# A change to a kernel

A Trainium2 kernel in raw Bass. Each change is traced through the code before it is run; then its result is given, and at the end why.

## The inputs

The reference program's inputs, by name, type and shape:

~~~text
L0_attn_x: float32 [2, 2048, 256]
L0_attn_W_aiv: float32 [256, 3072]
L0_attn_decay_bias: float32 [1024]
L0_attn_W_mix: float32 [1024, 256]
L0_attn_b_mix: float32 [256]
L0_ffn_router_DE: float32 [256, 8]
L0_ffn_w_in_shared_FD: float32 [512, 256]
L0_ffn_w_out_shared_DF: float32 [256, 512]
L0_ffn_w_swiglu_FD: float32 [512, 256]
L0_ffn_w_in_eDF: float32 [8, 256, 512]
L0_ffn_w_swiglu_eDF: float32 [8, 256, 512]
L0_ffn_w_out_eFD: float32 [8, 512, 256]
L0_c: float32 [2, 256]
L0_wmod: float32 [256, 1536]
L1_attn_Wq: float32 [256, 256]
L1_attn_Wk: float32 [64, 256]
L1_attn_Wv: float32 [64, 256]
L1_attn_Wo: float32 [256, 256]
L1_ffn_wqkv: float32 [2, 256, 1536]
L1_ffn_q_scale: float32 [2, 64]
L1_ffn_k_scale: float32 [2, 64]
L1_ffn_wo: float32 [2, 512, 256]
L1_ffn_ln_g: float32 [2, 256]
L1_ffn_ln_b: float32 [2, 256]
L1_ffn_w1: float32 [2, 256, 1364]
L1_ffn_b1: float32 [2, 1364]
L1_ffn_w2: float32 [2, 682, 256]
L1_ffn_b2: float32 [2, 256]
L1_c: float32 [2, 256]
L1_wmod: float32 [256, 1536]
~~~

## The kernel

This version passes the check below. Parts that the changes do not touch are left out, as marked.

~~~python
from contextlib import ExitStack
import numpy as np
import concourse.bass as bass
from concourse import mybir
F32 = mybir.dt.float32
F32R = mybir.dt.float32r
BF16 = mybir.dt.bfloat16
U32 = mybir.dt.uint32
I32 = mybir.dt.int32
ALU = mybir.AluOpType
ACT = mybir.ActivationFunctionType
AX_X = mybir.AxisListType.X
P = 128
D = 256
KD = D // P
NB = 2
SEQ = 2048
TPB = SEQ // P
NT = NB * TPB
BLK = 512
TB = BLK // P
NBLK = SEQ // BLK
EPS = 1e-5
MODS = ("shift_a", "scale_a", "gate_a", "shift_b", "scale_b", "gate_b")
SHIFT_A, SCALE_A, GATE_A, SHIFT_B, SCALE_B, GATE_B = range(6)
LN_SET = "natural_log_exp_and_others"
REC = 1024
NG = REC // P
# ... lines 29 to 31 left out
HALF = BLK // 2
# ... lines 33 to 37 left out
AH = 16
AHD = 16
AKV = 4
AG = AH // AKV
DEPTH = 2
LH = 8
LHD = 64
INNER = LH * LHD
KI = INNER // P
HID = 682
KH = -(-HID // P)
# ... lines 49 to 53 left out
FIRST_UNITS = NB * 4
SS_SCALE = 2.0 ** 20
SS_LOG = float(10 * np.log(2.0))
EXP = 8
FF = 512
KF = FF // P
CHOICES = 2
REGION = NB * SEQ + P
# ... lines 62 to 66 left out
class Pool:
    def __init__(self, nc, ctx, name, sems_until=None):
        self.nc, self.ctx, self.name = nc, ctx, name
        self.sems = []
        self.lifetime = sems_until or ctx
    def sb(self, name, shape, dt=F32):
        return self.ctx.enter_context(self.nc.sbuf_tensor(f"sb_{self.name}_{name}", shape, dt))
    def ps(self, name, shape, dt=F32):
        return self.ctx.enter_context(self.nc.psum_tensor(f"ps_{self.name}_{name}", shape, dt))
    def sem(self, name):
        self.sems.append(self.lifetime.enter_context(self.nc.semaphore(f"{self.name}_{name}")))
        return self.sems[-1]
    def clear_behind(self, pool):
        for sem in self.sems:
            pool.sem_clear(sem)
    def release(self):
        self.lifetime.close()
class BlockNorm:
    def __init__(self, m, keep, halves, scale, shift, banks=1, sems=None):
        self.banks = banks
        self.nc, self.keep, self.halves, self.scale, self.shift = m.nc, keep, halves, scale, shift
# ... lines 88 to 99 left out
    def normalise(self, dve, it, j=None):
        self.statistics(dve, it, j)
        for b in range(NB):
            self.scale_rows(dve, it, b, j)
    def statistics(self, dve, it, j=None):
        nc = self.nc
        j = it if j is None else j
        for b in range(NB):
            for t in range(TB):
                parts = self.halves(b, t, j)
                for k, part in enumerate(parts):
                    i = nc.vector.bn_stats(self.stats[:, b, t, k], part)
            i.then_inc(self.s_st, 1)
        dve.wait_ge(self.s_st, it * NB + NB)
        nc.vector.memset(self.settle[:], 0.0)
        for b in range(NB):
            for t in range(TB):
                i = nc.vector.bn_aggr(self.mv[:, b, t], self.stats[:, b, t, 0:len(self.halves(b, t, j))])
            i.then_inc(self.s_mv, 1)
# ... lines 119 to 129 left out
    def scale_rows(self, dve, it, b, j=None, ahead=False):
        nc = self.nc
        j = it if j is None else j
        dve.wait_ge(self.s_rstd, it * NB + b + 1)
        dve.wait_ge(self.s_mv, it * NB + b + 1)
        nc.vector.scalar_tensor_tensor(out=self.nmr[:, b], in0=self.mv[:, b, :, 0], scalar=-1.0,
                                       in1=self.rstd[:, b], op0=ALU.mult, op1=ALU.mult).then_inc(self.s_nmr, 1)
        dve.wait_ge(self.s_nmr, it * NB + b + 1)
        if ahead:
            dve.wait_ge(self.s_tr, ((it - 1) * NB + b + 1) * KD)
        for t in range(TB):
            parts = self.halves(b, t, j)
            w = D // len(parts)
            for k, part in enumerate(parts):
                i = nc.vector.tensor_scalar(self.xn[b][:, t, k * w:(k + 1) * w], part, self.rstd[:, b, t:t + 1],
                                            self.nmr[:, b, t:t + 1], ALU.mult, ALU.add)
        i.then_inc(self.s_xn, 1)
    def inverse_deviation(self, act, it):
        nc = self.nc
        for b in range(NB):
            act.wait_ge(self.s_mv, it * NB + b + 1)
            nc.scalar.activation(self.lnv[:, b], self.mv[:, b, :, 1], ACT.Ln,
                                 bias=self.keep["eps"][:, 0:1]).then_inc(self.s_ln, 1)
            act.wait_ge(self.s_ln, it * NB + b + 1)
            nc.scalar.activation(self.rstd[:, b], self.lnv[:, b], ACT.Exp, scale=-0.5).then_inc(self.s_rstd, 1)
    def turn(self, pe, it, b, k, bank, first=False):
# ... lines 156 to 180 left out
def gated_recurrence(nc, a, keep):
    x, modf, ident = keep["x"], keep["modf"], keep["ident"]
    XPARTS = ((0, 1), (1, 2), (2, 4), (4, 8))
    with ExitStack() as ctx:
# ... lines 185 to 189 left out
        rows = m.sb("rows", [NB, 4, D])
# ... lines 191 to 196 left out
        gate = m.sb("gate", [P, KD * NB])
        gbias = m.sb("gbias", [P, KD * NB])
        oT = m.sb("oT", [P, KD, HALF])
# ... lines 200 to 227 left out
        pso = m.ps("pso", [P, KD, HALF])
        pst = m.ps("pst", [P, BLK])
        s_w, s_wm, s_bm = m.sem("w_in"), m.sem("wmix_in"), m.sem("bmix_in")
        (s_init, s_gated, s_st, s_mv, s_ln, s_rstd, s_nmr, s_xn, s_tr, s_hT, s_oT, s_back) = (
            m.sem(n) for n in "init gated stats mv lnv rstd nmr xn tr hT oT back".split())
        (s_p, s_v, s_e, s_ec, s_u, s_l, s_lu, s_a, s_te, s_cum, s_rv, s_q, s_q2, s_ez, s_wt) = (
            m.sem(n) for n in "p v e ec u l lu a tend cum rv q q2 ez wt".split())
        s_tab, s_old, s_state, s_new, s_inc, s_mix, s_x = (
            m.sem(n) for n in "tables old state new inc mix xadd".split())
# ... lines 237 to 243 left out
        GROUPS = NB * NBLK
        US = GROUPS * NG
        TABLES = 6
        GUARDS = 4
# ... lines 248 to 252 left out
        with nc.Block() as block:
# ... lines 254 to 303 left out
            def _(act):
# ... lines 305 to 372 left out
                for s in range(US):
# ... lines 374 to 385 left out
                    if s >= NG + 6 and (s - NG - 6) % 4 == 0:
# ... lines 387 to 392 stand in the diff
            def _(dve):
                def statistics(G):
                    for n, (lo, hi) in enumerate(XPARTS):
                        if G == lo:
                            dve.wait_ge(s_xin[n], 16)
                    for t in range(TB):
                        i = nc.vector.bn_stats(stats[:, t], x[:, G * TB + t])
                    i.then_inc(s_st, 1)
                def columns(l, first, params):
                    done = 2 * l + first // SHIFT_B
# ... lines 403 to 408 left out
                def guard(l, q, part):
                    done = (l + part) * (GUARDS + 1)
# ... lines 411 to 435 left out
                def scale_rows(G):
                    dve.wait_ge(s_rstd, G + 1)
                    dve.wait_ge(s_mv, G + 1)
                    nc.vector.scalar_tensor_tensor(out=nmr[:], in0=mv[:, :, 0], scalar=-1.0, in1=rstd[:],
                                                   op0=ALU.mult, op1=ALU.mult).then_inc(s_nmr, 1)
                    dve.wait_ge(s_nmr, G + 1)
                    if G:
                        dve.wait_ge(s_tr, G * KD)
                    for t in range(TB):
                        i = nc.vector.tensor_scalar(xn[:, t], x[:, G * TB + t], rstd[:, t:t + 1], nmr[:, t:t + 1],
                                                    ALU.mult, ALU.add)
                    i.then_inc(s_xn, 1)
# ... lines 448 to 574 left out
                for s in range(US + CPB):
# ... lines 576 to 603 left out
                    if s < US and G + 1 < GROUPS:
# ... lines 605 to 608 left out
                        if g == 2:
                            scale_rows(G + 1)
# ... lines 611 to 616 stand in the diff
            @block.tensor
# ... lines 618 to 719 left out
        soft = {name: keep["soft"].sem(name) for name in ("before_in", "sorted")}
        t = {
            "w_in": m.sb("w_in", [P, EXP + 1, KD, FF]),
# ... lines 723 to 733 left out
def route_tokens(nc, a, keep, t):
    x, modf, ident = keep["x"], keep["modf"], keep["ident"]
    w_in, w_sw = t["w_in"], t["w_sw"]
    TI = NB * TB
    UF = NB * KF
# ... lines 739 to 747 stand in the diff
        w_out = m.sb("w_out", [P, KF, D])
# ... lines 749 to 753 left out
        before = m.sb("before", [P, P], BF16)
# ... lines 755 to 765 left out
        rows = m.sb("rows", [P, NBLK, TI, 2])
        gate = m.sb("gate", [P, TI, 2])
        gated = m.sb("gated", [P, TI, 2, D])
        act_f = m.sb("act_f", [P, 2, BLK])
        hid = m.sb("hid", [P, 2, KF, BLK])
# ... lines 771 to 783 left out
        pso = m.ps("pso", [P, TB, D])
# ... lines 785 to 794 left out
        with nc.Block() as block:
# ... lines 796 to 810 left out
            def _(pool):
# ... lines 812 to 814 left out
                for it in range(NBLK):
# ... lines 816 to 827 left out
                    for n in range(TI):
                        for c in range(2):
                            pool.indirect_dma_start(t["sorted"], bass.IndirectOffsetOnAxis(ap=rowu[:, n, c:c + 1], axis=0),
                                                    gated[:, n, c], None).then_inc(s_sorted, 16)
                    pool.wait_ge(s_settle, it + 1)
                    if it + 1 < NBLK:
                        for b in range(NB):
                            pool.wait_ge(s_og, it * NB + b + 1)
                            xt = x[:, it * TB + b * TPB:it * TB + b * TPB + TB]
# ... lines 837 to 844 stand in the diff
                    act.wait_ge(s_top, it + 1)
                    nc.scalar.activation(gate[:], top[:, :, 0:2], ACT.Exp, scale=-1.0).then_inc(s_es, 1)
                    for q in range(UF):
                        n = it * UF + q
                        act.wait_ge(s_pair, n + 1)
                        if q >= 2:
                            act.wait_ge(s_hid, n - 1)
# ... lines 852 to 855 left out
                        if ahead and q == UF - 1:
                            for b in range(NB):
                                for k in range(KD):
                                    norm.affine_chunk(act, it + 1, b, k, pst[:])
                for it in range(NBLK):
# ... lines 861 to 867 stand in the diff
                n_table = [0]
# ... lines 869 to 947 left out
                        nc.vector.tensor_tensor(og[:, b], pso[:], keep["gates"][:, 0, b:b + 1].broadcast_to([P, TB, D]),
                                                ALU.mult).then_inc(s_og, 1)
# ... lines 950 to 1042 left out
                    def down(b):
                        pe.wait_ge(s_hid, it * UF + (b + 1) * KF)
                        if b:
                            pe.wait_ge(s_og, it * NB + b)
                        for f in range(KF):
                            if ahead and b:
                                norm.turn(pe, it + 1, f // KD, f % KD, pst[:])
                            for n in range(TB):
                                i = nc.tensor.matmul(pso[:, n], hid[:, b, f, n * P:(n + 1) * P], w_out[:, f],
                                                     start=(f == 0 and n % 2 == 0), stop=(f == KF - 1 and n % 2 == 1),
                                                     skip_group_check=True)
                        i.then_inc(s_out, 1)
# ... lines 1055 to 1067 left out
def run_experts(nc, a, keep, t):
    w_in, w_sw, ident = t["w_in"], t["w_sw"], keep["ident"]
    FIRST, UNROLL = 5, 4
    with ExitStack() as ctx:
        m = Pool(nc, ctx, "exp", sems_until=keep["whole"])
        w_out = m.sb("w_out", [P, EXP + 1, KF, D])
        rows = m.sb("rows", [P, UNROLL, D])
        xT = m.sb("xT", [P, 2, KD, P])
        act_f = m.sb("act_f", [P, 2, FF])
        hid = m.sb("hid", [P, 2, FF])
# ... lines 1078 to 1080 left out
        ps = m.ps("ps", [P, 2, 2, FF])
        psh = m.ps("psh", [P, FF])
# ... lines 1083 to 1089 stand in the diff
            for n in range(1, FIRST):
                step(0, n)
# ... lines 1092 to 1095 left out
            for n in range(FIRST + rounds * UNROLL, XBLOCKS):
                step(0, n)
# ... lines 1098 to 1104 stand in the diff
                    row = sp.value_load(t["block_row"][0:1, bass.ds(base + k, 1)], min_val=0, max_val=LAST_ROW)
                    sp.dma_start(rows[:, k % UNROLL], t["sorted"][bass.ds(row, P)]).then_inc(s_in[k % UNROLL], 16)
                def store(base, k):
# ... lines 1108 to 1116 stand in the diff
                        load(base, k + 3)
# ... lines 1118 to 1165 left out
            def _(pe):
# ... lines 1167 to 1187 left out
                def down(base, k):
                    e = pe.value_load(t["block_expert"][0:1, bass.ds(base + k, 1)], min_val=0, max_val=EXP)
                    pe.wait_ge(s_hidT, base + k + 1)
                    if k:
                        pe.wait_ge(s_res, base + k)
                    else:
                        pe.wait_ge(s_wo, 16 * (EXP + 1))
                    for f in range(KF):
                        i = nc.tensor.matmul(pso[:, 0:D], hidT[:, k % 2, f * P:(f + 1) * P],
                                             w_out[:, bass.ds(e, 1), f].rearrange("p a f -> p (a f)"),
                                             start=(f == 0), stop=(f == KF - 1))
                    i.then_inc(s_out, 1)
# ... lines 1200 to 1203 left out
                def step(base, k):
# ... lines 1205 to 1208 left out
                    down(base, k - 1)
                pipeline(pe, step)
# ... lines 1211 to 1216 stand in the diff
    RINGS = 3
    TOKENS = 4
    QKV = D + 2 * AKV * AHD
    PLAIN, TURNED = 3, 3
    PARTS = 12
    FIRST_ROWS = 3
    GOT = 4
    with ExitStack() as ctx:
# ... lines 1225 to 1235 left out
        wo = m.sb("wo", [P, AG // 2, D])
        wog = m.sb("wog", [P, NB, AG // 2, D])
        kT = m.sb("kT", [P, NT, P])
# ... lines 1239 to 1244 left out
        raw = m.sb("raw", [P, AG * P])
# ... lines 1246 to 1248 left out
        sums = m.sb("sums", [P, AG * P])
        oT = m.sb("oT", [P, AG, P])
# ... lines 1251 to 1258 left out
        pso = m.ps("pso", [P, 512])
        psm = m.ps("psm", [P, 512])
        (s_w, s_pad, s_wog, s_sum, s_gated, s_in, s_st, s_mv, s_ln, s_rstd, s_nmr, s_xn, s_tr, s_hT, s_proj, s_qtok, s_ktok, s_qp, s_q, s_kp,
         s_k, s_v, s_zero, s_s, s_top, s_tt, s_qm, s_sT, s_e, s_cut, s_pv, s_raw, s_moved, s_logs, s_inv, s_oT, s_packed, s_out, s_x) = (
            m.sem(n) for n in ("w_in pad gated_wo sum gated in stats mv lnv rstd nmr xn tr hT proj qtok ktok qp q kp k v zero scores top topT "
                               "qm scoresT exp cut pv raw sums_moved logs inv oT oT_packed out xadd").split())
        s_lst, s_lmv, s_lln, s_lrstd, s_lnmr, s_lxn, s_lym = (
# ... lines 1266 to 1271 stand in the diff
            return u // TPB, u % TPB
# ... lines 1273 to 1285 left out
        with nc.Block() as block:
            @block.sync
            def _(sp):
                sp.dma_start(wqkv[:], a["att_wqkv"].rearrange("(k p) n -> p k n", p=P)).then_inc(s_w, 16)
                sp.dma_start(wo[:], a["att_wo"].rearrange("(g p) n -> p g n", p=P)).then_inc(s_w, 16)
                sp.dma_start(around[:], a["win_around"]).then_inc(s_w, 16)
# ... lines 1292 to 1294 left out
                def move_sums(u):
# ... lines 1296 to 1306 stand in the diff
                for u in range(NT + 1):
# ... lines 1308 to 1327 left out
                    nc.gpsimd.tensor_tensor(total[:, u % 2], total[:, u % 2], keep["gates"][:, 0, b], ALU.mult
                                            ).then_inc(s_gated, 1)
# ... lines 1330 to 1369 left out
            def _(act):
# ... lines 1371 to 1377 left out
                def normalise(u):
                    act.wait_ge(s_nmr, u + 1)
                    if u >= 2:
                        act.wait_ge(s_tr, u - 1)
                    nc.scalar.activation(xn[:, u % 2], x[:, u], ACT.Identity, scale=rstd[:, u % 2:u % 2 + 1],
                                         bias=nmr[:, u % 2:u % 2 + 1]).then_inc(s_xn, 1)
# ... lines 1384 to 1416 left out
                def copy_output(u):
                    act.wait_ge(s_pv, groups_before(u + 1))
                    if u:
# ... lines 1420 to 1425 stand in the diff
                        act.wait_ge(s_oT, u)
                    nc.scalar.activation(inverse[:], sums[:], ACT.Ln).then_inc(s_logs, 1)
                def invert_sums(u):
                    act.wait_ge(s_logs, u + 1)
                    nc.scalar.activation(inverse[:], inverse[:], ACT.Exp, scale=-1.0).then_inc(s_inv, 1)
                def step(s):
                    for k in range(SLOTS_PER_UNIT):
# ... lines 1433 to 1436 left out
                        if k == 1 and s + 2 < NT:
# ... lines 1438 to 1443 stand in the diff
                            copy_queries(s + 2)
# ... lines 1445 to 1452 left out
                        if k == 6 and s == NT:
# ... lines 1454 to 1459 stand in the diff
                    act.wait_ge(s_lln, 1)
# ... lines 1461 to 1471 left out
            def _(dve):
                def statistics(u):
                    dve.wait_ge(s_in, u + 1)
                    nc.vector.bn_stats(stats[:, u % 2], x[:, u]).then_inc(s_st, 1)
                    dve.wait_ge(s_st, u + 1)
                    if u >= 2:
                        dve.wait_ge(s_ln, u - 1)
                    nc.vector.bn_aggr(mv[:, u % 2], stats[:, u % 2]).then_inc(s_mv, 1)
# ... lines 1480 to 1486 left out
                    nc.vector.tensor_tensor(total[:, u % 2], total[:, u % 2], keep["gates"][:, 0, b], ALU.mult
                                            ).then_inc(s_gated, 1)
# ... lines 1489 to 1508 left out
                def maxima(u, k):
# ... lines 1510 to 1513 left out
                    first, pair = 0 if where(u)[1] else P, n // 2
                    if pair >= 2:
                        dve.wait_ge(s_top, 2 * (pair - 1))
                    for j in range(2):
# ... lines 1518 to 1523 stand in the diff
                        dve.wait_ge(s_out, u)
                    nc.vector.tensor_tensor(oT[:].rearrange("p g n -> p (g n)"), raw[:], inverse[:], ALU.mult).then_inc(s_oT, 1)
                def add_output(u):
                    dve.wait_ge(s_out, u + 1)
                    nc.vector.tensor_tensor(x[:, u], psm[:, 0:D], x[:, u], ALU.add).then_inc(s_x, 1)
                def step(s):
                    for k in range(SLOTS_PER_UNIT):
                        if k == 4 and s + 2 < NT:
                            copy_key_tokens(s + 2)
                        if k == 7 and s + 2 < NT:
# ... lines 1534 to 1539 stand in the diff
                            divide(s - 3)
                        if k == 1 and s + 3 < NT:
                            statistics(s + 3)
# ... lines 1543 to 1564 left out
                nc.vector.memset(ktok[:], 0.0).then_inc(s_pad, 1)
                nc.vector.memset(qtok[:], 0.0).then_inc(s_pad, 1)
                nc.vector.memset(v[:, :, :, 1], 1.0).then_inc(s_pad, 1)
                nc.vector.memset(sums[:], 1.0).then_inc(s_pad, 1)
                dve.wait_ge(s_pad, 4)
                nc.vector.memset(ktok[:, :, :, AHD:AHD + 1], -1.0).then_inc(s_pad, 1)
# ... lines 1571 to 1580 stand in the diff
            @block.tensor
            def _(pe):
# ... lines 1583 to 1650 left out
                def values(u, n):
# ... lines 1652 to 1659 left out
                    for p in range(AKV):
                        c = (p + 2) % 4
                        rows = slice(c * 32, (c + 1) * 32)
# ... lines 1663 to 1665 left out
                    i.then_inc(s_pv, 1)
# ... lines 1667 to 1672 stand in the diff
                    elif u + 2 < NT:
                        pe.wait_ge(s_qm, u + 3)
                    else:
                        pe.wait_ge(s_x, u)
# ... lines 1677 to 1679 left out
                def step(s):
                    for k in range(SLOTS_PER_UNIT):
# ... lines 1682 to 1707 left out
                        if k == 7 and 0 <= s - 1 < NT:
# ... lines 1709 to 1715 stand in the diff
    w, wo, scl, angles, mask, identb = (S[n] for n in ("w", "wo", "scl", "angles", "mask", "identb"))
    L, sem = layer, S["loc"]
    TILES = TPB * NB
    F = L * TILES
    with ExitStack() as ctx:
# ... lines 1721 to 1737 left out
        kT = m.sb("kT", [P, NB, KI, 2, P])
# ... lines 1739 to 1746 left out
        oT = m.sb("oT", [P, INNER])
        psa = m.ps("psa", [P, 3, 512])
        psw = m.ps("psw", [P, 2, 2, 512])
        pso = m.ps("pso", [P, 512])
        s_angles = [sem[f"angles_in{n}"] for n in range(RING)]
        s_carry, s_xs0, norm, I0 = sem["carry"], sem["shifted_first"], S["norm"], L * NBLK
        (s_w, s_k8, s_masks, s_pad, s_st, s_mv, s_ln, s_rstd, s_nmr, s_xn, s_ym, s_in, s_tab, s_hTp, s_hT, s_q,
         s_k, s_v, s_vcp, s_t1, s_t2, s_krot, s_krope, s_rope, s_sq, s_ss, s_ssm, s_lnss, s_rn, s_sc8, s_ksc) = (
            sem[n] for n in ("w_in", "scale_in", "masks_in", "pad", "stats", "mv", "lnv", "rstd", "nmr", "xn", "ymul", "in",
                             "tab", "hTp", "hT", "q", "k", "v", "vcp", "t1", "t2", "krot", "krope", "rope", "sq", "ss", "ssm",
                             "lnss", "rn", "sc8", "ksc"))
# ... lines 1758 to 1769 left out
        with nc.Block() as block:
# ... lines 1771 to 1790 left out
            def _(pool):
# ... lines 1792 to 1813 left out
                def spread_sums(i):
# ... lines 1815 to 1817 left out
                        pool.wait_ge(s_riTp, F + i)
# ... lines 1819 to 1829 stand in the diff
                    if i + 1 < TILES:
# ... lines 1831 to 1837 left out
            def _(act):
# ... lines 1839 to 1846 left out
                def normalise(i):
                    j, b, tile = at(i)
                    n = i - LEAD
                    act.wait_ge(s_nmr, n + 1)
                    if n >= 2:
                        act.wait_ge(s_ym, n - 1)
                    nc.scalar.activation(xn[:, n % 2], x[:, tile], ACT.Identity, scale=rstd[:, n % 2:n % 2 + 1],
                                         bias=nmr[:, n % 2:n % 2 + 1]).then_inc(s_xn, 1)
# ... lines 1855 to 1894 left out
                def copy_sums(i):
# ... lines 1896 to 1902 stand in the diff
                inverse_norms(0)
# ... lines 1904 to 1933 left out
                def statistics(i):
                    j, b, tile = at(i)
                    n = i - LEAD
                    nc.vector.bn_stats(stats[:, n % 2], x[:, tile]).then_inc(s_st, 1)
                    dve.wait_ge(s_st, n + 1)
                    if n >= 2:
                        dve.wait_ge(s_ln, n - 1)
                    nc.vector.bn_aggr(mv[:, n % 2], stats[:, n % 2]).then_inc(s_mv, 1)
# ... lines 1942 to 2064 left out
            def _(pe):
# ... lines 2066 to 2095 left out
                def masks(i):
# ... lines 2097 to 2100 left out
                    for hf in range(2):
                        for i2 in range(2):
                            nc.tensor.matmul(psw[:, hf, i2].rearrange("p (h n) -> p h n", h=2), identb[:],
                                             mask[:, form:form + 1].broadcast_to([P, 2, 2 * P]),
                                             start=True, stop=False, skip_group_check=True)
                def scores(i):
# ... lines 2107 to 2112 stand in the diff
                                hh, r = hf * 4 + h * 2 + i2, i2 * LHD
                                t = nc.tensor.matmul(psw[:, hf, i2, h * 256:(h + 1) * 256], qT[r:r + LHD, b, hh // 2],
                                                     kT[r:r + LHD, b, hh // 2].rearrange("p s n -> p (s n)"), start=False,
# ... lines 2116 to 2187 left out
    sem = S["loc"]
    sp.dma_start(S["w"][:], a["wqkv"][layer].rearrange("(k p) n -> p k n", p=P)).then_inc(sem["w_in"], 16)
    sp.dma_start(S["wo"][:], a["loc_wo"][layer].rearrange("(k p) n -> p k n", p=P)).then_inc(sem["w_in"], 16)
    sp.dma_start(S["scl"][:], a["qk_scale"][layer:layer + 1].broadcast_to([P, 2, LHD])).then_inc(sem["scale_in"], 16)
def load_mlp_weights(sp, a, S, layer):
    full, s_w = (KH - 1) * P, S["mlp"]["w_in"]
# ... lines 2194 to 2198 left out
def gated_mlp(nc, a, keep, S, layer):
    L, x, y, xs_b, sem = layer, keep["x"], S["y"], S["xs_b"], S["mlp"]
    w1, w2, b2, col = (S[n] for n in ("w1", "w2", "b2", "col"))
    LAST = L == DEPTH - 1
    with ExitStack() as ctx:
        m = Pool(nc, ctx, f"mlp{layer}")
        norm = S["norm"]
        norm.hold(m, 1)
        hT = norm.hT
        gl = m.sb("gl", [P, 2, BLK])
        hid = m.sb("hid", [P, 2, KH, BLK])
        ps = m.ps("ps", [P, 2, 2, BLK])
# ... lines 2211 to 2223 stand in the diff
            @block.sync
            def _(sp):
                tail = y[:, NB * TPB - 1, P:D]
                sp.dma_start(xs_b[1:P, NB - 1, TPB - 1], tail[0:P - 1]).then_inc(s_xs, 16)
                sp.dma_start(xs_b[0:1, NB - 1, TPB], tail[P - 1:P]).then_inc(s_xs, 16)
                if not LAST:
# ... lines 2230 to 2245 stand in the diff
                        nc.gpsimd.tensor_tensor(yt, x[:, tiles(n)], yt, ALU.add).then_inc(s_fin, 1)
            @block.scalar
            def _(act):
# ... lines 2249 to 2255 left out
                for j in range(NBLK):
                    it, ahead = I0 + j, j + 1 < NBLK
# ... lines 2258 to 2276 left out
            def _(dve):
# ... lines 2278 to 2286 stand in the diff
                for j in range(NBLK):
                    it, ahead = I0 + j, j + 1 < NBLK
                    for q in range(UF):
                        n, f, b = it * UF + q, q % KH, q // KH
                        M = P if f < KH - 1 else HTAIL
                        dve.wait_ge(s_gl, n + 1)
                        c = 2 * KD + f
                        nc.vector.scalar_tensor_tensor(out=hid[0:M, b, f], in0=ps[0:M, q % 2, 0], scalar=col[0:M, c:c + 1],
                                                       in1=gl[0:M, q % 2], op0=ALU.add, op1=ALU.mult).then_inc(s_hid, 1)
                        if LAST and j and q == 1:
                            gate(j * NB - 1)
                        if ahead and q == STATS:
# ... lines 2299 to 2313 stand in the diff
                    for k in range(KD):
                        norm.turn(pe, it, b, k, pst[:, k])
                pe.wait_ge(s_w, (L + 1) * 80)
                for j in range(NBLK):
                    it, ahead = I0 + j, j + 1 < NBLK
                    def up(q):
# ... lines 2320 to 2323 left out
                        if q >= 2:
                            pe.wait_ge(s_hid, n - 1)
# ... lines 2326 to 2328 left out
                        for i2, k in turns:
                            at = i2 * HIGH if f == KH - 1 else 0
# ... lines 2331 to 2347 stand in the diff
                            turn(I0, 1)
                        if q == KH + 1:
# ... lines 2350 to 2355 left out
def attention_buffers(nc, ctx, keep):
    m = Pool(nc, ctx, "stk")
    S = {
# ... lines 2359 to 2364 left out
        "wo": m.sb("wo", [P, KI, D]),
# ... lines 2366 to 2372 left out
def mlp_buffers(keep, S):
    m = S["pool"]
    y = S["y"] = m.sb("y", [P, NT, D])
    xs_b = S["xs_b"] = m.sb("xs_b", [P, NB, TPB + 1, P])
    S["w1"] = m.sb("w1", [P, KD, 2 * HID])
# ... lines 2378 to 2384 stand in the diff
    S["norm"].hold(m, 0)
# ... lines 2386 to 2393 left out
        s_o = m.sem("stored")
# ... lines 2395 to 2399 left out
def build_program(nc, a, stages=(1, 2, 3, 4)):
    with ExitStack() as ctx:
        m = Pool(nc, ctx, "keep")
        keep = {
            "x": m.sb("x", [P, NT, D]),
            "ident": m.sb("ident", [P, P]),
            "modf": m.sb("modf", [P, 2, 6, KD * NB]),
            "gates": m.sb("gates", [P, 3, NB, D]),
# ... lines 2408 to 2412 left out
            "mod_rows": nc.dram_tensor("mod_rows", [DEPTH, NB, ROWS], F32).ap(),
            "results": nc.dram_tensor("expert_results", [XBLOCKS * P, D], F32).ap(),
            "sorted": nc.dram_tensor("sorted_tokens", [(EXP + 1) * REGION, D], F32).ap(),
# ... lines 2416 to 2421 left out
        with nc.Block() as block:
            @block.vector
            def _(dve):
                nc.vector.memset(keep["eps"][:], EPS).then_inc(s_c, 1)
                nc.vector.memset(keep["one"][:], 1.0).then_inc(s_c, 1)
                nc.vector.memset(keep["u_log"][:], U_LOG).then_inc(s_c, 1)
# ... lines 2428 to 2436 stand in the diff
                experts(nc, a, keep)
        if 3 in stages:
            S = attention_buffers(nc, ctx, keep)
# ... lines 2440 to 2465 left out
    wo = np.asarray(inputs["L1_attn_Wo"]).T.reshape(AKV, 2, AG // 2, AHD, D)
# ... lines 2467 to 2479 left out
        part = np.zeros((DEPTH, KH * P), np.float32)
# ... lines 2481 to 2489 left out
    before = np.where(key >= q, 0, far)
    after = np.where(key <= q, 0, far)
# ... lines 2492 to 2520 left out
~~~

## The check

Each version is built for the chip and then run in the instruction-level simulator with its race detector on. The run must end, and the outputs must be finite and agree with the reference within bounds. A version can fail by a data race, a semaphore race, a deadlock, NaN or inf, wrong values, a read of memory that it has not written, or a refusal by the build. The simulator fills memory that was never written with NaN and refuses most reads of bytes that still belong to an earlier tile.

## Change 1, to the kernel above

~~~diff
--- before.py
+++ after.py
@@ -387,6 +387,7 @@
                         mixed((s - NG - 6) // 4)
                 chunk_decays(US - 1)
                 copy_rows(1)
+                keep["route_norm"].inverse_deviation(act, 0)
                 for n in range((US - NG - 6 + 3) // 4, 2 * GROUPS):
                     mixed(n)
             @block.vector
@@ -611,6 +612,8 @@
                     if s < US:
                         floors(s)
                 columns(1, SHIFT_A, 2)
+                dve.wait_ge(s_x, 2 * (NBLK + 1))
+                keep["route_norm"].statistics(dve, 0)
                 add_half(2 * GROUPS - 2)
                 guarded_rows(1)
                 add_half(2 * GROUPS - 1)
@@ -739,9 +742,7 @@
     with ExitStack() as ctx:
         m = Pool(nc, ctx, "route", sems_until=ExitStack())
         t["route"] = m
-        norm = BlockNorm(m, keep, lambda b, t, it: [x[:, bass.ds(it * TB + b * TPB + t, 1)]],
-                         lambda b, k: modf[:, 0, SCALE_B, NB * k + b:NB * k + b + 1],
-                         lambda b, k: modf[:, 0, SHIFT_B, NB * k + b:NB * k + b + 1])
+        norm = keep["route_norm"]
         for b in range(NB):
             norm.hold(m, b)
         hT = norm.hT
@@ -837,8 +838,6 @@
                             nc.gpsimd.tensor_tensor(xt, xt, og[:, b], ALU.add).then_inc(s_x, 1)
             @block.scalar
             def _(act):
-                nc.scalar.preload_act_table_set(LN_SET)
-                norm.inverse_deviation(act, 0)
                 norm.affine(act, 0, lambda b, k: ps[:, b, k])
                 def step(it, ahead):
                     nc.scalar.preload_act_table_set(LN_SET)
@@ -861,7 +860,8 @@
                     step(it, it + 1 < NBLK)
             @block.vector
             def _(dve):
-                norm.normalise(dve, 0)
+                for b in range(NB):
+                    norm.scale_rows(dve, 0, b)
                 nc.vector.memset(ones[:], 1.0).then_inc(s_ones, 1)
                 dve.wait_ge(s_w, 16 * 5)
                 nc.vector.tensor_copy(run[:], region[:]).then_inc(s_run, 1)
@@ -1083,7 +1083,7 @@
         pso = m.ps("pso", [P, 512])
         s_turned, s_xT, s_mid, s_sw, s_silu, s_hid, s_hturned, s_hidT, s_out, s_res = (
             m.sem(n) for n in "turned xT mid sw silu hid hturned hidT out res".split())
-        s_wo = m.sem("w_out_in")
+        s_wo = keep["soft"].sem("w_out_in")
         s_in = [m.sem(f"rows_in{n}") for n in range(UNROLL)]
         s_st = [m.sem(f"stored{n}") for n in range(UNROLL)]
         def pipeline(eng, step):
@@ -1098,7 +1098,11 @@
         with nc.Block() as block:
             @block.gpsimd
             def _(pool):
+                for e in range(EXP + 1):
+                    src = a["L0_ffn_w_out_eFD"][e] if e < EXP else a["shared_out"]
+                    pool.dma_start(w_out[:, e], src.rearrange("(k p) d -> p k d", p=P)).then_inc(s_wo, 16)
                 t["route"].clear_behind(pool)
+                keep["layer0"].clear_behind(pool)
             @block.sync
             def _(sp):
                 def load(base, k):
@@ -1108,9 +1112,6 @@
                     sp.dma_start(t["results"][bass.ds((base + k) * P, P)], res[:, k % UNROLL]).then_inc(s_st[k % UNROLL], 16)
                 for n in range(UNROLL):
                     load(0, n)
-                for e in range(EXP + 1):
-                    src = a["L0_ffn_w_out_eFD"][e] if e < EXP else a["shared_out"]
-                    sp.dma_start(w_out[:, e], src.rearrange("(k p) d -> p k d", p=P)).then_inc(s_wo, 16)
                 def step(base, k):
                     if not (isinstance(base, int) and k + 3 >= XBLOCKS):
                         sp.wait_ge(s_turned, base + k)
@@ -1211,6 +1212,7 @@
                 turn_hidden(0, XBLOCKS - 1)
                 down(0, XBLOCKS - 1)
     t["route"].release()
+    keep["layer0"].release()
 def windowed_attention(nc, a, keep, S):
     x, modf, ident, row, results = keep["x"], keep["modf"], keep["ident"], keep["row"], keep["results"]
     SC = float(AHD) ** -0.5
@@ -1266,6 +1268,8 @@
             m.sem(f"lead_{n}") for n in "stats mv ln rstd nmr xn ymul".split())
         s_got = [keep["soft"].sem(f"win_got{n}") for n in range(GOT)]
         SLOTS_PER_UNIT = AH // 2
+        def lanes(u, queue):
+            return range(AKV) if u < NT - 1 else range(queue * 2, queue * 2 + 2)
         def lead_tile(i):
             return i // NB + i % NB * TPB
         def where(u):
@@ -1296,11 +1300,11 @@
                     sp.wait_ge(s_raw, u + 1)
                     if u:
                         sp.wait_ge(s_logs, u)
-                    for c in range(AKV):
+                    for c in lanes(u, 0):
                         sp.dma_start(sums[c * 32:c * 32 + AHD], raw[c * 32 + AHD:c * 32 + 32]).then_inc(s_moved, 16)
                 def pack_output(u):
                     sp.wait_ge(s_oT, u + 1)
-                    for c in range(AKV):
+                    for c in lanes(u, 0):
                         sp.dma_start(oT[c * 32 + AHD:c * 32 + 32, 0:AG // 2], oT[c * 32:c * 32 + AHD, AG // 2:AG]
                                      ).then_inc(s_packed, 16)
                 sp.wait_ge(s_pad, 5)
@@ -1420,6 +1424,15 @@
                         act.wait_ge(s_moved, u * AKV * 16)
                         act.wait_ge(s_oT, u)
                     nc.scalar.copy(raw[:], pso[:]).then_inc(s_raw, 1)
+                def move_last_sums():
+                    act.wait_ge(s_raw, NT)
+                    for c in lanes(NT - 1, 1):
+                        act.dma_start(sums[c * 32:c * 32 + AHD], raw[c * 32 + AHD:c * 32 + 32]).then_inc(s_moved, 16)
+                def pack_last_output():
+                    act.wait_ge(s_oT, NT)
+                    for c in lanes(NT - 1, 1):
+                        act.dma_start(oT[c * 32 + AHD:c * 32 + 32, 0:AG // 2], oT[c * 32:c * 32 + AHD, AG // 2:AG]
+                                      ).then_inc(s_packed, 16)
                 def log_sums(u):
                     act.wait_ge(s_moved, (u + 1) * AKV * 16)
                     if u:
@@ -1438,6 +1451,9 @@
                             modulate(s + 2)
                         if k == 3 and 0 <= s - 2 < NT:
                             copy_output(s - 2)
+                        if k == 3 and s - 2 == NT - 1:
+                            act.wait_ge(s_logs, NT - 1)
+                            move_last_sums()
                         if k == 4 and s + 2 < NT:
                             copy_tokens(s + 2)
                         if k == 6 and s + 2 < NT:
@@ -1454,6 +1470,8 @@
                             lead_deviation()
                         if k == 2 and s == NT + 1:
                             lead_rows()
+                        if k == 7 and s == NT + 1:
+                            pack_last_output()
                 def lead_deviation():
                     act.wait_ge(s_lmv, 1)
                     nc.scalar.activation(lead_lnv[:], lead_mv[:, :, 1], ACT.Ln, bias=keep["eps"][:, 0:1]).then_inc(s_lln, 1)
@@ -1518,6 +1536,10 @@
                         nc.vector.tensor_tensor_reduce(masked[:, pair % 2, j, 0:keys], pss[:, (n + j) % PLAIN, 0:keys],
                                                        around[:, first:first + keys], 1.0, -3e38, ALU.add, ALU.max,
                                                        qtok[:, u % TOKENS, g, c + j, AHD:AHD + 1]).then_inc(s_top, 1)
+                def gate_output_weights(b):
+                    dve.wait_ge(s_w, 48)
+                    nc.vector.tensor_tensor(wog[:, b], wo[:], keep["gates"][:, 1, b:b + 1].broadcast_to([P, AG // 2, D]),
+                                            ALU.mult).then_inc(s_wog, 1)
                 def divide(u):
                     dve.wait_ge(s_inv, u + 1)
                     if u:
@@ -1534,6 +1556,8 @@
                             copy_keys(s + 2)
                         if k == 5 and s == -2:
                             combine(2)
+                        if k == 6 and s < 0:
+                            gate_output_weights(s + 2)
                         if 0 <= s < NT:
                             maxima(s, k)
                         if k == 0 and 0 <= s - 3 < NT:
@@ -1571,10 +1595,6 @@
                 combine(0)
                 statistics(0)
                 offsets(0)
-                dve.wait_ge(s_w, 48)
-                for b in range(NB):
-                    nc.vector.tensor_tensor(wog[:, b], wo[:], keep["gates"][:, 1, b:b + 1].broadcast_to([P, AG // 2, D]),
-                                            ALU.mult).then_inc(s_wog, 1)
                 combine(1)
                 dve.wait_ge(s_pad, 5)
                 steps(step)
@@ -1667,6 +1687,7 @@
                 def project_out(u):
                     b, _ = where(u)
                     pe.wait_ge(s_packed, (u + 1) * AKV * 16)
+                    pe.wait_ge(s_wog, 2)
                     if u + 5 < NT:
                         pe.wait_ge(s_qtok, u + 6)
                         pe.wait_ge(s_v, u + 6)
@@ -1709,7 +1730,6 @@
                             values(s - 1, 1)
                 pe.wait_ge(s_w, 48)
                 pe.wait_ge(s_pad, 5)
-                pe.wait_ge(s_wog, 2)
                 steps(step)
 def local_attention(nc, a, keep, S, layer):
     ident, x, y, xs_b = keep["ident"], keep["x"], S["y"], S["xs_b"]
@@ -1819,11 +1839,11 @@
                     nc.gpsimd.tensor_tensor(rotated(spread[:]), ri[:, b].unsqueeze(2).broadcast_to([P, LH, LHD]),
                                             keep["one"][:].unsqueeze(1).broadcast_to([P, LH, LHD]), ALU.mult
                                             ).then_inc(s_spread, 1)
-                nc.gpsimd.memset(v[:, :, 1], 0.0).then_inc(s_pad, 1)
-                nc.gpsimd.memset(kT[:, :, :, 1], 0.0).then_inc(s_pad, 1)
                 nc.gpsimd.memset(hT[:, :, 1, 0:1], 0.0).then_inc(s_pad, 1)
                 pool.wait_ge(s_k8, (L + 1) * 16)
                 tables(0)
+                nc.gpsimd.memset(v[:, :, 1], 0.0).then_inc(s_pad, 1)
+                nc.gpsimd.memset(kT[:, :, :, 1], 0.0).then_inc(s_pad, 1)
                 add_queries(0)
                 tables(1)
                 for i in range(TILES):
@@ -1896,7 +1916,7 @@
                     act.wait_ge(s_riTp, F + i + 1)
                     nc.scalar.copy(oT[:], psw[:, 0, 0]).then_inc(s_riT, 1)
                 nc.scalar.preload_act_table_set(LN_SET)
-                act.wait_ge(s_pad, (L + 1) * 3)
+                act.wait_ge(s_pad, L * 3 + 1)
                 copy_input(0)
                 squares(0)
                 copy_values(0)
@@ -2107,6 +2127,8 @@
                     j, b, _ = at(i)
                     pe.wait_ge(s_qT, F + i + 1)
                     pe.wait_ge(s_kT, F + i + 1)
+                    if i == 0:
+                        pe.wait_ge(s_pad, (L + 1) * 3)
                     for hf in range(2):
                         for h in range(2):
                             for i2 in range(2):
@@ -2211,13 +2233,16 @@
         pso = m.ps("pso", [P, TB, D])
         pst = m.ps("pst", [P, KD, BLK])
         s_xs = S["loc"]["shifted"]
-        s_w, s_pair, s_gl, s_hid, s_out, s_yo, s_y, s_gate, s_fin, s_store = (
-            sem[n] for n in ("w_in", "pair", "gelu", "hid", "out", "yo", "y", "gated", "final", "stored"))
+        s_w, s_pair, s_gl, s_hid, s_out, s_yo, s_y, s_gate, s_fin, s_store, s_late = (
+            sem[n] for n in ("w_in", "pair", "gelu", "hid", "out", "yo", "y", "gated", "final", "stored", "late"))
         UF = NB * KH
         STATS = 3
         TURN = KH + 2
         I0 = L * NBLK
         BLOCKS = NBLK * NB
+        def late_rows(h):
+            first = tiles(BLOCKS - 1).start + h * (TB // 2)
+            return slice(first, first + TB // 2)
         def tiles(n):
             return slice(n // NB * TB + n % NB * TPB, n // NB * TB + n % NB * TPB + TB)
         with nc.Block() as block:
@@ -2230,16 +2255,27 @@
                     load_attention_weights(sp, a, S, L + 1)
                 else:
                     out = a["y"].rearrange("(t p) d -> p t d", p=P)
-                    for n in range(BLOCKS):
+                    for n in range(BLOCKS - 1):
                         sp.wait_ge(s_fin, n + 1)
                         sp.dma_start(out[:, tiles(n)], y[:, tiles(n)]).then_inc(s_store, 16)
-                    sp.wait_ge(s_store, 16 * BLOCKS)
+                    for h in range(2):
+                        sp.wait_ge(s_fin, BLOCKS + h)
+                        sp.dma_start(out[:, late_rows(h)], y[:, late_rows(h)]).then_inc(s_store, 16)
+                    sp.wait_ge(s_store, 16 * (BLOCKS + 1))
             @block.gpsimd
             def _(pool):
                 pool.wait_ge(s_w, (L + 1) * 80)
-                for n in range(BLOCKS):
+                late = y[:, tiles(BLOCKS - 1)]
+                nc.gpsimd.tensor_tensor(late, late, b2[:].broadcast_to([P, TB, D]), ALU.add).then_inc(s_late, 1)
+                if LAST:
+                    pool.wait_ge(s_late, L + 1)
+                    nc.gpsimd.tensor_tensor(late, late, keep["gates"][:, 2, NB - 1:NB].broadcast_to([P, TB, D]), ALU.mult
+                                            ).then_inc(s_late, 1)
+                    pool.wait_ge(s_late, L + 2)
+                    nc.gpsimd.tensor_tensor(late, x[:, tiles(BLOCKS - 1)], late, ALU.add).then_inc(s_late, 1)
+                for n in range(BLOCKS - 1):
                     yt = y[:, tiles(n)]
-                    pool.wait_ge(s_yo, L * BLOCKS + n + 1)
+                    pool.wait_ge(s_yo, L * (BLOCKS + 1) + n + 1)
                     nc.gpsimd.tensor_tensor(yt, yt, b2[:].broadcast_to([P, TB, D]), ALU.add).then_inc(s_y, 1)
                     if LAST:
                         pool.wait_ge(s_gate, n + 1)
@@ -2278,9 +2314,23 @@
                 def gate(n):
                     b = n % NB
                     yt = y[:, tiles(n)]
-                    dve.wait_ge(s_y, L * BLOCKS + n + 1)
+                    dve.wait_ge(s_y, L * (BLOCKS - 1) + n + 1)
                     nc.vector.tensor_tensor(yt, yt, keep["gates"][:, 2, b:b + 1].broadcast_to([P, TB, D]),
                                             ALU.mult).then_inc(s_gate, 1)
+                def finish():
+                    dve.wait_ge(s_late, 4 if LAST else 1)
+                    done = L * (BLOCKS + 1) + BLOCKS - 1
+                    for h in range(2):
+                        part = pso[:, 2 * h:2 * h + 2]
+                        dve.wait_ge(s_out, done + h + 1)
+                        if LAST:
+                            g = gl[:, h].rearrange("p (t d) -> p t d", d=D)
+                            nc.vector.tensor_tensor(g, part, keep["gates"][:, 2, NB - 1:NB].broadcast_to([P, TB // 2, D]),
+                                                    ALU.mult).then_inc(s_yo, 1)
+                            dve.wait_ge(s_yo, done + h + 1)
+                            nc.vector.tensor_tensor(y[:, late_rows(h)], g, y[:, late_rows(h)], ALU.add).then_inc(s_fin, 1)
+                        else:
+                            nc.vector.tensor_tensor(y[:, late_rows(h)], part, y[:, late_rows(h)], ALU.add).then_inc(s_yo, 1)
                 dve.wait_ge(s_w, (L + 1) * 80)
                 dve.wait_ge(s_xs, (L + 1) * (TPB * NB - FIRST_UNITS) * 32)
                 norm.scale_rows(dve, I0, 1, 0)
@@ -2299,15 +2349,17 @@
                             norm.statistics(dve, it + 1, j + 1)
                         if ahead and q in (STATS + 2, STATS + 3):
                             norm.scale_rows(dve, it + 1, q - STATS - 2, j + 1, ahead=True)
-                        if q == KH + 3 or q == UF - 1:
+                        if q == UF - 1 and not ahead:
+                            if LAST:
+                                gate(j * NB)
+                            finish()
+                        elif q == KH + 3 or q == UF - 1:
                             bb = 0 if q == KH + 3 else 1
-                            dve.wait_ge(s_out, it * NB + bb + 1)
+                            dve.wait_ge(s_out, L * (BLOCKS + 1) + j * NB + bb + 1)
                             yt = y[:, j * TB + bb * TPB:j * TB + bb * TPB + TB]
                             nc.vector.tensor_tensor(yt, pso[:], yt, ALU.add).then_inc(s_yo, 1)
-                        if LAST and q == UF - 2:
+                        if LAST and q == UF - 2 and ahead:
                             gate(j * NB)
-                if LAST:
-                    gate(BLOCKS - 1)
             @block.tensor
             def _(pe):
                 def turn(it, b):
@@ -2331,17 +2383,23 @@
                             i = nc.tensor.matmul(ps[at:at + M, q % 2, i2], w1[:, k, i2 * HID + f * P:i2 * HID + f * P + M],
                                                  hT[b][:, k], start=(k == 0), stop=(k == KD - 1), skip_group_check=True)
                         i.then_inc(s_pair, 1)
-                    def down(b):
-                        pe.wait_ge(s_hid, it * UF + (b + 1) * KH)
-                        if j or b:
-                            pe.wait_ge(s_yo, it * NB + b)
+                    def products(b, rows):
                         for f in range(KH):
                             M = P if f < KH - 1 else HTAIL
-                            for t in range(TB):
+                            for t in rows:
                                 i = nc.tensor.matmul(pso[:, t], hid[0:M, b, f, t * P:(t + 1) * P], w2[0:M, f],
                                                      start=(f == 0 and t % 2 == 0), stop=(f == KH - 1 and t % 2 == 1),
                                                      skip_group_check=True)
                         i.then_inc(s_out, 1)
+                    def down(b):
+                        pe.wait_ge(s_hid, it * UF + (b + 1) * KH)
+                        if j or b:
+                            pe.wait_ge(s_yo, L * (BLOCKS + 1) + j * NB + b)
+                        if ahead or not b:
+                            products(b, range(TB))
+                        else:
+                            for h in range(2):
+                                products(b, range(2 * h, 2 * h + 2))
                     for q in range(UF):
                         up(q)
                         if j == 0 and q == 1:
@@ -2378,7 +2436,7 @@
     S["w2"] = m.sb("w2", [P, KH, D])
     S["b2"] = m.sb("b2", [P, 1, D])
     col = S["col"] = m.sb("col", [P, 2 * KD + 2 * KH])
-    S["mlp"] = {name: m.sem(f"mlp_{name}") for name in "w_in pair gelu hid out yo y gated final stored".split()}
+    S["mlp"] = {name: m.sem(f"mlp_{name}") for name in "w_in pair gelu hid out yo y gated final stored late".split()}
     sems = {name: m.sem(f"mlp_norm_{name}") for name in "stats mv lnv rstd nmr xn tr hT".split()}
     S["norm"] = BlockNorm(m, keep, lambda b, t, j: [y[:, j * TB + b * TPB + t, 0:P], xs_b[:, b, j * TB + t]],
                           lambda b, k: col[:, k:k + 1], lambda b, k: col[:, KD + k:KD + k + 1], banks=KD, sems=sems)
@@ -2428,9 +2486,12 @@
                 nc.vector.memset(keep["ss_log"][:], SS_LOG).then_inc(s_c, 1)
                 dve.wait_ge(s_c, 4)
         with ExitStack() as layer0:
-            early = Pool(nc, layer0, "layer0")
+            early = keep["layer0"] = Pool(nc, layer0, "layer0", sems_until=ExitStack())
             keep["moe_scale_row"] = early.sb("moe_scale_row", [P, NB, D])
             keep["moe_shift_row"] = early.sb("moe_shift_row", [P, NB, D])
+            keep["route_norm"] = BlockNorm(early, keep, lambda b, t, it: [keep["x"][:, it * TB + b * TPB + t]],
+                                           lambda b, k: keep["modf"][:, 0, SCALE_B, NB * k + b:NB * k + b + 1],
+                                           lambda b, k: keep["modf"][:, 0, SHIFT_B, NB * k + b:NB * k + b + 1])
             if 1 in stages:
                 gated_recurrence(nc, a, keep)
             if 2 in stages:
~~~

### Trace

1. Hunks in order.
- Recurrence, scalar: `inverse_deviation(act, 0)` goes before the tail `mixed(n)`.
- Recurrence, vector: a wait on `s_x` for 10, then `statistics(dve, 0)`.
- Route: `norm` becomes `keep["route_norm"]`. Its own first statistics, table preload and deviation go, and of `norm.normalise(dve, 0)` only `scale_rows` is left.
- Experts: `w_out` loads move from sync to gpsimd, `s_wo` becomes a soft semaphore, and `layer0` semaphores are cleared and released.
- Window attention: the last unit's moves of `sums` and `oT` split over two queues, the `wog` products move into steps, and PE's `s_wog` wait moves.
- Local attention: two pad memsets come later, the scalar wait becomes `L * 3 + 1`, and `scores(0)` waits for all pads.
- MLP: the last block is split into two halves. `s_late` is new, `y[:, tiles(7)]` gets its bias (and gate and x) early on gpsimd, and `s_out`, `s_yo` and `s_y` are recounted.
- Build: `route_norm` is made in the `layer0` pool.

2. Is x final for the early statistics? NB = 2, NBLK = 4, TB = 4, TPB = 16. Block 0 reads tiles 0..3 and 16..19, which are groups 0 and 4. The wait is 2*(4+1) = 10 halves, which covers groups 0..4. Later halves touch tiles 20 and up. This closes on `dve.wait_ge(s_x, 2 * (NBLK + 1))`. The new part `[keep["x"][:, it * TB + b * TPB + t]]` is [P, D] and matches `self.xn[b][:, t, ...]`.

3. Can scalar and vector block each other there? Scalar's loop calls `mixed` at s = 14, 18, ..., 62, so n = 0..12. The tail starts at (64-8-6+3)//4 = 13. `inverse_deviation` waits for `s_mv`, which needs the vector statistics. Those follow the vector loop, while of the halves only `add_half(14)` and `add_half(15)` come after them. If `add_half(13)` is in the loop and waits on the result of `mixed(13)`, a cycle exists. The bodies of `mixed` and `add_half`, and the loop's calls, are left out. This remains an open deadlock risk that the printed lines do not settle.

4. Route and experts. `scale_rows(dve, 0, b)` waits for `s_rstd` and `s_mv` at b+1, both raised in the earlier block. Its `s_nmr` starts fresh. The `w_out` loads give 9*16 = 144 on `s_wo`, and PE waits `16 * (EXP + 1)` = 144. Only full completion passes that count, as the Trainium skill page on DMA requires. The layer0 semaphores have their users in blocks already past; the clear is on gpsimd inside the expert block, with no printed user there.

5. Window attention, u = 31. Sync takes lanes 0 and 1, scalar takes 2 and 3. Together they add 64 to `s_moved`, and `log_sums(31)` waits for 32*64, the full total. The source is ready by `act.wait_ge(s_raw, NT)` and old readers of `sums` are done by `act.wait_ge(s_logs, NT - 1)`. `pack_last_output` waits for `s_oT` 32 at s = 33, k = 7. `divide(31)` is at vector s = 34 and needs `invert_sums(31)`, whose call is not printed. The `wog` products run at s = -2 and -1, k = 6, and `project_out` waits for 2. This holds as far as it is printed.

6. Local pads. The first memset is now hT's, so scalar's `L * 3 + 1` names that one. Slot 1 of `kT` and `v` is zeroed later, and `scores(0)` waits for `(L + 1) * 3` before reading it. When the first writer of slot 1 comes is left out.

7. MLP counts. PE increments `s_out` seven times for blocks 0..6 and twice for block 7, so 9 per layer = BLOCKS + 1. `s_yo` is 7 from plain adds and 2 from `finish` in each layer, also 9. `s_y` is 7 per layer. For L = 0 `s_late` ends at 1. For L = 1 it goes to 2, is waited as L+1 = 2, then 3, waited as L+2 = 3, then 4, and `finish` waits for 4. `s_fin` goes 7, 8, 9, and sync waits 8 and 9. Stores total 9*16. All agree.

8. MLP banks and shapes. `pso` is [P, 4, 256] fp32, 4 KiB, two banks. `products(b, range(2*h, 2*h+2))` starts on t = 0 or t = 2, each bank's first matmul, so the halves are in separate banks. `finish` reads half 0 while PE may write half 1, in another bank. `gl[:, h]` is 512 elements, viewed as 2 by 256. That closes.

9. Who else reads `y[:, tiles(7)]`? `tiles(7)` = 7//2*4 + 16 = 28, so slice 28..31. The norm is built with `lambda b, t, j: [y[:, j * TB + b * TPB + t, 0:P], xs_b[:, b, j * TB + t]]`. For j = 3, b = 1 that is y tiles 28..31, columns 0..127. So these are inputs of the last block's normalisation as well as the residual.

10. When are they read? At j = 2, q = STATS = 3, vector runs `norm.statistics(dve, it + 1, j + 1)`. At q = 6 it runs `scale_rows(..., 1, j + 1, ahead=True)`, which reads the same y again.

11. When does gpsimd write them? It waits only for `pool.wait_ge(s_w, (L + 1) * 80)`, the weights, and then runs `tensor_tensor(late, late, b2..., ALU.add)` over all 256 columns of tiles 28..31. Before the change, the write of block n waited for `s_yo` n+1, which is raised after PE has consumed that block's normalised rows. The new write has no such wait. Vector in turn waits for `s_late` only inside `finish`, at the end.

12. Can another chain order the two? Vector's path to the statistics has `s_w`, `s_xs`, `s_gl` and `s_out` waits, none raised by gpsimd in the printed lines, and the gpsimd body between its first wait and the write is printed in full. The Trainium skill's architecture page says engines run independently unless a semaphore stands between them. Hence the write and the `bn_stats` reads race. On the likely schedule the bias, and in layer 1 gate and x too, land first, so the values would also be wrong.

13. A second reader is sync's `tail = y[:, NB * TPB - 1, P:D]`. It is tile 31, columns 128..255, copied by DMA into `xs_b` at the start of the block. Gpsimd writes those bytes with no wait on `s_xs`. This is another unordered pair.

14. Weighing. The MLP race on `y` tiles 28..31 follows from printed lines alone and holds on every schedule, since no edge exists. Wrong values would follow from it. The cycle of step 3 would come earlier in the program, but rests on left-out bodies. The forecast is that the race detector reports the gpsimd write of `late` against a read of `y` in the MLP.

Verdict before the run: it fails with a data race (chance of passing: 4 in 100).

### Result

The version deadlocked.

~~~text
DeadlockException: Deadlock detected!
simulate(): machine quiescent with 11 timeline(s) still parked — deadlock:
  Core 0: DVE waits for PE, PE waits for ACT, ACT waits for DVE.
  The program has branches, so an instruction said to be still to come may never run.
  Core 0: DVE is stuck at I-3341 (TensorTensor, kernel.py:542): rec_back (Sem123) is 13 and must be >= 14. PE I-4411 (Matmult, kernel.py:667) would add 1, but comes 4 instructions after I-4407, where PE is stuck; 2 more instructions would add to it.
  Core 0: PE is stuck at I-4407 (EventSemaphore, just before kernel.py:667): rec_oT (Sem122) is 13 and must be >= 14. ACT I-1177 (Activation, kernel.py:353) would add 1, but comes 6 instructions after I-1167, where ACT is stuck; 2 more instructions would add to it.
  Core 0: ACT is stuck at I-1167 (Activation, kernel.py:151): layer0_mv (Sem102) is 0 and must be >= 1. DVE I-3387 (BNStatsAggregate, kernel.py:117) would add 1, but comes 31 instructions after I-3341, where DVE is s
~~~

## Trying a fix

Step 3: ACT awaits layer0_mv 1 before mixed(13), DVE awaits rec_back 14 before those statistics, and PE awaits rec_oT 14. The deviation belongs after the tail. Steps 9 to 13 and an unordered `s_fin` increment in `finish` are mended too.

~~~diff
--- before.py
+++ after.py
@@ -388,7 +388,7 @@
                 chunk_decays(US - 1)
                 copy_rows(1)
-                keep["route_norm"].inverse_deviation(act, 0)
                 for n in range((US - NG - 6 + 3) // 4, 2 * GROUPS):
                     mixed(n)
+                keep["route_norm"].inverse_deviation(act, 0)
             @block.vector
             def _(dve):
@@ -2267,12 +2267,13 @@
                 pool.wait_ge(s_w, (L + 1) * 80)
                 late = y[:, tiles(BLOCKS - 1)]
-                nc.gpsimd.tensor_tensor(late, late, b2[:].broadcast_to([P, TB, D]), ALU.add).then_inc(s_late, 1)
-                if LAST:
-                    pool.wait_ge(s_late, L + 1)
-                    nc.gpsimd.tensor_tensor(late, late, keep["gates"][:, 2, NB - 1:NB].broadcast_to([P, TB, D]), ALU.mult
-                                            ).then_inc(s_late, 1)
-                    pool.wait_ge(s_late, L + 2)
-                    nc.gpsimd.tensor_tensor(late, x[:, tiles(BLOCKS - 1)], late, ALU.add).then_inc(s_late, 1)
                 for n in range(BLOCKS - 1):
+                    if n == BLOCKS - 3:
+                        nc.gpsimd.tensor_tensor(late, late, b2[:].broadcast_to([P, TB, D]), ALU.add).then_inc(s_late, 1)
+                        if LAST:
+                            pool.wait_ge(s_late, L + 1)
+                            nc.gpsimd.tensor_tensor(late, late, keep["gates"][:, 2, NB - 1:NB].broadcast_to([P, TB, D]),
+                                                    ALU.mult).then_inc(s_late, 1)
+                            pool.wait_ge(s_late, L + 2)
+                            nc.gpsimd.tensor_tensor(late, x[:, tiles(BLOCKS - 1)], late, ALU.add).then_inc(s_late, 1)
                     yt = y[:, tiles(n)]
                     pool.wait_ge(s_yo, L * (BLOCKS + 1) + n + 1)
@@ -2320,4 +2321,6 @@
                 def finish():
                     dve.wait_ge(s_late, 4 if LAST else 1)
+                    if LAST:
+                        dve.wait_ge(s_fin, BLOCKS - 1)
                     done = L * (BLOCKS + 1) + BLOCKS - 1
                     for h in range(2):
~~~

Mixed 13 to 15 no longer await the statistics, and vector needs no deviation in that block. In the MLP, iteration 4 waits for the fifth `s_yo` of the layer, after vector read tiles 28 to 31, so `late` at iteration 5 is ordered. Waiting for `s_fin` 7 orders the two last increments after gpsimd's seven, and `gate(6)` precedes that wait. Left-out readers of pads and calls in window attention remain the main risk. Chance of passing: 66 in 100.

The patched version passed the check.

The run confirms that the cycle is gone; it was not run on a chip. Going by the message and the printed vector tail, any place after `mixed(13)` would very likely also close it, so "belongs after the tail" is too strong: `mixed(14)` and `mixed(15)` very likely need not come first. In the MLP, `late` starts later, at iteration 5. The passing run covers all hunks together, so neither MLP hunk is proven alone.

## Why change 1 failed

The deciding rule is each queue's program order, taken from the code and the message. Before the change, the scalar wait on these statistics stood in the route block, behind the whole recurrence, so no `mixed` was behind it. The Trainium skill's page on PSUM says the ScalarE and VectorE queues are strict FIFO, and its TensorE page that matmuls stay in order, so a chip would hang as well (not run).

The trace in hindsight. Step 3 found this very cycle and left it open: "an open deadlock risk that the printed lines do not settle". Step 14 then ranked it below the MLP race. The vector engine's printed tail, `add_half(2 * GROUPS - 2)` and `add_half(2 * GROUPS - 1)`, means 14 and 15. Half 13 therefore very likely comes before `statistics`, and a half can hardly be added before its mixed product exists. The step did not draw this conclusion.

The count of 13 was right, as were the MLP totals of step 7. That step did not ask who raises each count of `s_fin`. Sync waits for 7 before it stores block 6, and six gpsimd increments plus the first from `finish` could make that 7 while the last gpsimd add was pending. The vector increment was ordered neither after that wait nor after the seventh gpsimd increment.

The race between gpsimd and vector in steps 9 to 12 is sound for layer 0 only. Step 12 is wrong that vector's path holds no wait on a count that gpsimd raises, and so is step 14 that no edge exists. In layer 1 the printed `gate(3)`, at j = 2 and q = 1, waits on `s_y`, which gpsimd raises only after its `late` writes. There those writes come before the statistics at q = 3, and the fault is wrong values on every schedule, not a race with vector. The deadlock came first, so no run reached either. In the patched version the `s_yo` wait of iteration 4 puts the vector reads before the write of `late`. The DMA reader of step 13 is likely covered by the same wait, through vector's earlier wait on `s_xs`. That rests on the `s_xs` increments of the local attention, which are left out.

To carry over. When a wait on another engine is hoisted ahead of other work, here a tail loop, list what is still behind it, here by loop index, and check whether the awaited engine needs any of it, directly or through a third engine, before it reaches the increment. The indices of the other engine's own tail show which ones it has likely had to finish. When a second engine begins to raise a semaphore, check every lower count that is waited for, and not the total alone.
